# A change to a kernel

A Trainium2 kernel in Tile. Each change is traced through the code before it is run; then its result is given, and at the end why.

## The inputs

From the reference program:

~~~python
kernel_name = 'mk_adj_preln_d2_adj_256_fd6e89'
def setup_inputs(seed: int = 0):
    np.random.seed(seed)
    _w = jnp.asarray
    def _rec_inputs():
        import jax
        import jax.numpy as jnp
        _gk = jax.random.key(seed)
        x = -0.0002928 + 1 * jax.random.normal(jax.random.fold_in(_gk, 1), (16, 1024, 256), jnp.float32)
        _a = jax.random.bernoulli(jax.random.fold_in(_gk, 2), 0.0078125, (1024, 1024))
        _a = jnp.logical_or(_a, jnp.swapaxes(_a, -1, -2))
        _a = jnp.logical_or(_a, jnp.eye(1024, dtype=bool))
        _af = _a.astype(jnp.float32)
        _af = _af * jax.random.uniform(jax.random.fold_in(_gk, 3), (1024, 1024), jnp.float32, 0.05, 5.06092)
        adj = _af
        return x, adj
    x, adj = _rec_inputs()
    def _L0_gnn_setup():
        import jax, jax.numpy as jnp
        import numpy as np
        HEADS = 4
        key = jax.random.key(seed)
        k1, k2, k3 = jax.random.split(key, 3)
        B, N, C = (16, 1024, 256)
        x = jax.random.normal(k1, (B, N, C), dtype=jnp.float32)
        para = jnp.ones((1, C, 32, 32), dtype=jnp.float32)
        adj = jax.random.normal(k2, (N, N), dtype=jnp.float32)
        kv_w = jax.random.normal(k3, (C, 2 * C), dtype=jnp.float32) * 0.02
        return {'x': x, 'para': para, 'adj': adj, 'kv_w': kv_w}
    _L0_gnn_all = _L0_gnn_setup()
    _L0_gnn_in = {k: v for k, v in _L0_gnn_all.items() if k in ('para', 'kv_w', )}
    del _L0_gnn_all
    def _L1_gnn_setup():
        import jax, jax.numpy as jnp
        import numpy as np
        EPS = 1e-05
        def _batchnorm(x, gamma, beta):
            mu = jnp.mean(x, axis=0)
            var = jnp.var(x, axis=0)
            return (x - mu) * jax.lax.rsqrt(var + EPS) * gamma + beta
        key = jax.random.key(seed)
        ks = jax.random.split(key, 4)
        b, n, d, h, o = (32, 2048, 256, 512, 256)
        features = jax.random.normal(ks[0], (b, n, d), dtype=jnp.float32)
        A = jax.random.uniform(ks[1], (n, n), dtype=jnp.float32)
        lim1 = float(np.sqrt(6.0 / (d + h)))
        W1 = jax.random.uniform(ks[2], (h, d), minval=-lim1, maxval=lim1, dtype=jnp.float32)
        b1 = jnp.zeros((h,), jnp.float32)
        lim2 = float(np.sqrt(6.0 / (h + o)))
        W2 = jax.random.uniform(ks[3], (o, h), minval=-lim2, maxval=lim2, dtype=jnp.float32)
        b2 = jnp.zeros((o,), jnp.float32)
        g1 = jnp.ones((h,), jnp.float32)
        be1 = jnp.zeros((h,), jnp.float32)
        g2 = jnp.ones((o,), jnp.float32)
        be2 = jnp.zeros((o,), jnp.float32)
        return {'features': features, 'A': A, 'W1': W1, 'b1': b1, 'g1': g1, 'be1': be1, 'W2': W2, 'b2': b2, 'g2': g2, 'be2': be2}
    _L1_gnn_all = _L1_gnn_setup()
    _L1_gnn_in = {k: v for k, v in _L1_gnn_all.items() if k in ('W1', 'b1', 'g1', 'be1', 'W2', 'b2', 'g2', 'be2', )}
    del _L1_gnn_all
    return {
        "x": x,
        "adj": adj,
        "L0_gnn_para": _L0_gnn_in["para"],
        "L0_gnn_kv_w": _L0_gnn_in["kv_w"],
        "L1_gnn_W1": _L1_gnn_in["W1"],
        "L1_gnn_b1": _L1_gnn_in["b1"],
        "L1_gnn_g1": _L1_gnn_in["g1"],
        "L1_gnn_be1": _L1_gnn_in["be1"],
        "L1_gnn_W2": _L1_gnn_in["W2"],
        "L1_gnn_b2": _L1_gnn_in["b2"],
        "L1_gnn_g2": _L1_gnn_in["g2"],
        "L1_gnn_be2": _L1_gnn_in["be2"],
    }
~~~

## The kernel

This version passes the check below. Parts that the changes do not touch are left out, as marked.

~~~python
import math
from contextlib import ExitStack
import concourse.bass as bass
import concourse.tile as tile
from concourse import mybir
from concourse.bass import ts
from concourse.masks import make_identity
from concourse._compat import with_exitstack
F32 = mybir.dt.float32
AF = mybir.ActivationFunctionType
ALU = mybir.AluOpType
AX = mybir.AxisListType
PSUM = bass.MemoryType.PSUM
DRAM = bass.MemoryType.DRAM
P = 128
# ... lines 16 to 39 left out
):
    nc = tc.nc
    B, N, C = x.shape
    HD = C // HEADS
    F1 = W1.shape[0]
    NC = N // P
    CC = C // P
    FC = F1 // P
    NH = N // 512
    TT = B * N // 512
    SCALE = (1.0 + 1e-06) / (math.sqrt(HD) + 1e-06)
    const = ctx.enter_context(tc.tile_pool(name="fconst", bufs=1))
    dram = ctx.enter_context(tc.tile_pool(name="fdram", bufs=1, space=DRAM))
# ... lines 53 to 59 stand in the diff
    z1_d = [dram.tile([P, FC, 512], F32, tag=f"fz1_{t}", name=f"fz1_{t}") for t in range(TT)]
    ident = const.tile([P, P], F32, tag="ident", name="f_ident")
    make_identity(nc, ident)
# ... lines 63 to 72 left out
    lasting = ctx.enter_context(tc.tile_pool(name="flasting", bufs=1))
# ... lines 74 to 79 left out
    class BatchNorm:
        def __init__(self, st, n, gamma, beta, name, offset=None):
            self.st, self.gamma, self.beta, self.offset = st, gamma, beta, offset
            self.mv = const.tile([P, n, 2], F32, tag=f"{name}_mv", name=f"f_{name}_mv")
            one = lambda k: const.tile([P, n], F32, tag=f"{name}_{k}", name=f"f_{name}_{k}")
            self.var, self.rstd, self.ms = one("var"), one("rstd"), one("ms")
            self.s, self.t = one("s"), one("t")
        def invert(self, f0, f1, triples=None):
            for f in range(f0, f1):
                nc.vector.bn_aggr(
                    self.mv[:, f, :],
                    self.st[:, f, :, :].rearrange("p t s -> p (t s)")
                    if triples is None
                    else triples,
                )
            at = slice(f0, f1)
            nc.vector.tensor_scalar_add(self.var[:, at], self.mv[:, at, 1], EPS)
            nc.gpsimd.tensor_tensor(
                self.rstd[:, at], self.var[:, at], mhalf[:, : f1 - f0], ALU.pow
            )
            if self.offset is not None:
                mean = self.mv[:, at, 0]
                nc.vector.tensor_add(mean, mean, self.offset[:, at])
                nc.vector.tensor_sub(mean, self.offset[:, at], mean)
        def affine(self, f0, f1):
            at = slice(f0, f1)
            nc.vector.tensor_mul(self.s[:, at], self.rstd[:, at], self.gamma[:, at])
            if self.offset is not None:
                for f in range(f0, f1):
                    one = slice(f, f + 1)
# ... lines 110 to 122 left out
    def relu_on(z, f2):
        for i in range(2):
            f = f2 + i
            nc.scalar.activation(
# ... lines 127 to 129 left out
                bias=bn1.t[:, f : f + 1],
                scale=bn1.s[:, f : f + 1],
# ... lines 132 to 142 left out
    with ExitStack() as stage:
        ps_s = stage.enter_context(tc.tile_pool(name="fps_s", bufs=3, space=PSUM))
        big = stage.enter_context(tc.tile_pool(name="fbig", bufs=1))
        two = stage.enter_context(tc.tile_pool(name="ftwo", bufs=2))
        w4 = stage.enter_context(tc.tile_pool(name="fw4", bufs=5))
        pp = stage.enter_context(tc.tile_pool(name="fpp", bufs=NC))
        ow = stage.enter_context(tc.tile_pool(name="fow", bufs=1))
        small = stage.enter_context(tc.tile_pool(name="fsmall", bufs=2))
        st1 = big.tile([P, FC, TT, 6], F32, tag="st1", name="f_st1")
        bn1.st = st1
        def load_x(b, step=NC):
# ... lines 154 to 159 left out
        adj_t = []
# ... lines 161 to 172 left out
        class Norm:
# ... lines 174 to 204 left out
            def stats(self, c0, c1):
                for c in range(c0, c1):
                    nc.vector.bn_stats(self.st[:, c, :], self.xt[:, c, :])
                for c in range(c0, c1):
                    nc.vector.bn_aggr(self.mv[:, c, :], self.st[:, c, :])
            def invert(self, c0=0, c1=NC):
                at = slice(c0, c1)
                nc.vector.tensor_scalar_add(self.var[:, at], self.mv[:, at, 1], EPS)
                nc.gpsimd.tensor_tensor(
                    self.rstd[:, at], self.var[:, at], mhalf[:, : c1 - c0], ALU.pow
                )
# ... lines 216 to 225 left out
            def relu(self, c0, c1, shifts=True):
# ... lines 227 to 230 left out
                for c in range(c0, c1):
                    nc.scalar.activation(
# ... lines 233 to 235 left out
                        bias=self.shift[:, c : c + 1],
                        scale=self.rstd[:, c : c + 1],
                        accum_out=None if self.sums is None else self.sums[:, c : c + 1],
                    )
        norms, hs, sums_of, cols, rows, ws = {}, {}, {}, {}, {}, {}
        def prepare_start(b):
            sums_of[b] = small.tile([P, NC], F32, tag="sums", name=f"f_sums_{b}")
# ... lines 243 to 248 left out
        def prepare_row(b):
# ... lines 250 to 271 left out
            w = w4.tile([P, N], F32, tag="w4", name="f_w_0_0")
            for g in range(NH):
                at = slice(512 * g, 512 * (g + 1))
                nc.scalar.activation(
                    w[:, at], first[:, at], AF.Abs, bias=cols[0][:, 0:1], scale=0.5 / C
# ... lines 277 to 279 left out
            for g in range(NH):
                at = slice(512 * g, 512 * (g + 1))
                nc.vector.scalar_tensor_tensor(
                    w[:, at], w[:, at], 1.0, adj_t[0][:, at], ALU.subtract, ALU.mult
                )
            ws[0, 0] = w
        def weights(b, c):
            differences(b, c)
            masked(b, c)
        def differences(b, c, w=None):
            if w is None:
                w = w4.tile([P, N], F32, tag="w4", name=f"f_w_{b}_{c}")
            nc.scalar.activation(
                w, rows[b], AF.Abs, bias=cols[b][:, c : c + 1], scale=0.5 / C
# ... lines 294 to 299 stand in the diff
        hTs = {}
        def turn_h(b, queue=nc.gpsimd):
            hTs[b] = []
            for d in range(CC):
                t = pp.tile([P, 4, NC, 32], F32, tag="acc", name=f"f_hQ_{b}_{d}", bufs=2)
                nc.vector.transpose(
                    t.rearrange("p k c r -> p c k r"),
                    hs[b][:, :, ts(d, P)].rearrange("p c (k i) -> p c k i", k=4),
                )
                to = pp.tile([P, N], F32, tag="p", name=f"f_hT_{b}_{d}")
                for a in range(4):
                    for k in range(4):
                        queue.dma_start(
                            to[ts(k, 32), ts(a, 32 * NC)],
                            t[ts(a, 32), k].rearrange("i c r -> i (c r)"),
                        )
                hTs[b].append(to)
        def graph(b, between):
            gps = [ps_s.tile([P, N], F32, tag="s", name=f"f_gps_{b}_{d}") for d in range(CC)]
            hT = None
            para_t = []
            for c in range(NC):
                for step in between.get(c, ()):
                    step()
                if c == 5:
                    for d in range(CC):
                        t = w4.tile([P, N], F32, tag="w4", name=f"f_para_{b}_{d}")
# ... lines 327 to 344 left out
            kT = big.tile([P, CC, N], F32, tag="kT", name=f"f_kT_{b}")
            qT = big.tile([P, CC, N], F32, tag="qT", name=f"f_qT_{b}")
# ... lines 347 to 352 left out
            for d in range(CC):
# ... lines 354 to 363 left out
                nc.scalar.copy(kT[:, d, :], ps)
                queries(d)
            for step in values(b, hT, v):
                step()
            return qT, kT, v
        def values(b, hT, v):
            copies = []
            for c4 in range(0, NC, 4):
# ... lines 372 to 380 left out
                        )
                copies.append(
# ... lines 383 to 392 stand in the diff
        def pair_sums(b, n0, n1):
            n = n1 - n0
            a = h_pairs(b, n0, n1)
            t = pp.tile([P, 4, 2, P], F32, tag="p", name=f"f_gs_{b}_{n0}")
            s1, s2, s3, s4 = (t[:, q, :n] for q in range(4))
            nc.vector.tensor_sub(s3, a(0, 0), a(1, 0))
            nc.vector.tensor_add(s1, a(1, 0), a(1, 1))
            nc.vector.tensor_sub(s2, s1, a(0, 0))
            nc.vector.tensor_sub(s4, a(0, 1), s2)
            nc.gpsimd.dma_start(
                gs_d[b][:, 4 * n0 : 4 * n1].rearrange("p (s n) q -> p s n q", s=4), t[:, :, :n]
            )
        def turn_h_aside(b):
            for d in range(CC):
                t = pp.tile([P, 4, NC, 32], F32, tag="p", name=f"f_hQ_{b}_{d}")
                nc.vector.transpose(
                    t.rearrange("p k c r -> p c k r"),
                    hs[b][:, :, ts(d, P)].rearrange("p c (k i) -> p c k i", k=4),
                )
                to = hT_d[b][d].rearrange("(k i) n -> i k n", k=4)
                for a in range(4):
                    nc.gpsimd.dma_start(
                        to[:, :, ts(a, 32 * NC)],
                        t[ts(a, 32)].rearrange("i k c r -> i k (c r)"),
# ... lines 417 to 441 stand in the diff
                nc.sync.dma_start(t, hT_d[b][d])
# ... lines 443 to 461 stand in the diff
            def make_t1(n):
                t1[n] = part_w(n, 0, 1)
                nc.vector.tensor_sub(t1[n], t1[n], part_w(n, 0, 0))
            def make_t2(n):
                nc.vector.tensor_sub(t2[n], part_w(n, 1, 1), t1[n])
            def make_t4(n):
                t4[n] = part_w(n, 1, 0)
                nc.vector.tensor_sub(t4[n], t4[n], t2[n])
            x = ps_t.tile([P, 512], F32, tag="t", name=f"f_gpsx_{b}")
            m7 = ps_o.tile([P, 512], F32, tag="o", name=f"f_gps7_{b}")
            c_of = {(d, g): gps[d][:, ts(g, 512)] for d in range(CC) for g in range(NH)}
            def one(ps, left, right, n, more=True, fresh=False):
                nc.tensor.matmul(
                    ps,
                    left,
                    right,
                    start=fresh and n == 0,
                    stop=(n == PAIRS - 1),
                    skip_group_check=more,
                )
# ... lines 482 to 559 stand in the diff
            kt1 = part(0, 1)
            nc.vector.tensor_sub(kt1, kt1, part(0, 0))
            nc.vector.tensor_sub(kt4, part(1, 0), kt2)
            norm.shifts(0, 4)
            nc.vector.tensor_add(room[:, 3], room[:, 1], m7)
# ... lines 565 to 571 stand in the diff
            class Seven:
                def __init__(self, name, n, c, turned):
# ... lines 574 to 582 left out
                def product(self, m):
                    w = lambda i, k: kvw_t[:, k, ts(2 * self.n + i, P)]
                    s = lambda q: sums[:, self.n, q]
                    left, right = {
# ... lines 587 to 589 left out
                        4: (w(1, 1), kt4),
                        5: (s(0), kt1),
                        6: (s(1), kt2),
                        7: (s(2), kt3),
                    }[m]
                    ps, more = self.ps["x" if m in (1, 3, 5, 6) else m], m in (3, 5, 6)
                    if not self.turned:
                        nc.tensor.matmul(
                            ps, left, right, start=not more, stop=True, skip_group_check=more
                        )
                        return
                    for n in range(4):
                        nc.tensor.matmul(
                            ps[:, n],
                            right[:, ts(n, P)],
                            left,
                            start=not more and n == 0,
# ... lines 607 to 611 left out
                def add(self, i, j, m):
# ... lines 613 to 618 left out
            V.add(0, 0, 2)
# ... lines 620 to 622 left out
            for d in range(CC):
                nc.vector.tensor_mul(qT[:, d, :], both(d), qT[:, d, :])
            V.product(7)
            V.product(5)
            V.copy(1, 1)
# ... lines 628 to 633 stand in the diff
            norm.invert(4, NC)
            V.product(4)
            V.product(3)
            V.copy(0, 1)
            V.add(1, 0, 4)
            K = Seven("k", 0, lambda i, j: kT[:, i, ts(j, 512)], False)
# ... lines 640 to 643 left out
            K.add(0, 0, 2)
# ... lines 645 to 650 left out
            if last:
                for step in todo:
                    step()
# ... lines 654 to 660 left out
            def late():
                K.add(1, 0, 7)
                K.add(1, 1, 7)
                K.add(1, 0, 4)
            if last:
                late()
# ... lines 667 to 676 stand in the diff
                    for e in range(2):
                        rows_e = slice(e * HD, (e + 1) * HD)
                        nc.tensor.matmul(
                            ps[:, e, :],
                            kT[rows_e, pair, ts(m, P)],
                            qT[rows_e, pair, ts(g, 512)],
# ... lines 683 to 685 left out
                    p = pp.tile([P, 2, 512], F32, tag="p", name=f"f_p_{b}_{s}_{m}")
                    nc.scalar.activation(p, ps, AF.Exp)
                    p_of[s, m] = p
                    if m == 1:
                        acc = pp.tile(
                            [P, 2, 512], F32, tag="acc", name=f"f_acc_{b}_{s}", bufs=2
                        )
                        nc.vector.tensor_add(acc, p_of[s, 0], p)
                        acc_of[s] = acc
                    elif m == 3:
                        odd = ow.tile([P, 2, 16, 32], F32, tag="sums", name=f"f_sums_{b}_{s}")
# ... lines 697 to 702 left out
                    if m == 5 and within:
                        within()
# ... lines 705 to 710 stand in the diff
                nc.vector.transpose(
                    t.rearrange("p e j i -> p (e j i)"),
                    acc_of.pop(s).rearrange("p e q -> p (e q)"),
                )
                if pair == 0:
                    red_of[g] = small.tile(
                        [P, HEADS // 2, 2, 16], F32, tag="red", name=f"f_red_{b}_{g}", bufs=1
                    )
                nc.vector.tensor_reduce(red_of[g][:, pair], t, AX.X, ALU.add)
            def values(s):
                g, pair = steps[s]
                o_of[s] = ps_o.tile([P, 512], F32, tag="o", name=f"f_o_{b}_{s}")
                for m in range(NC):
                    p = p_of.pop((s, m))
# ... lines 725 to 732 left out
                if pair == 0:
                    oT_of[g] = ow.tile(
# ... lines 735 to 740 left out
            def finish(g):
                kept = {}
                def collect():
# ... lines 744 to 748 left out
                def invert():
                    t = small.tile([32, HEADS // 2, 2, 16], F32, tag="rec", name=f"f_rec_{b}_{g}")
                    every = t.rearrange("p h e j -> p (h e j)")
                    nc.vector.tensor_reduce(every, kept["parts"], AX.X, ALU.add)
                    nc.vector.reciprocal(every, every)
                    nc.vector.tensor_tensor(most, most, every, ALU.max)
                    nc.vector.tensor_tensor(least, least, every, ALU.min)
                    kept["rec"] = t
                def spread():
                    t = small.tile([P, HEADS // 2, 4, 4], F32, tag="recs", name=f"f_recs_{b}_{g}")
                    for a in range(4):
                        nc.scalar.copy(
                            t[ts(a, 32)].rearrange("p h j c -> p h c j"),
                            kept["rec"][:, :, a // 2].rearrange("p h (c j) -> p h c j", c=4),
                        )
                    kept["recs"] = t
                def scale():
                    oT = oT_of.pop(g)
                    blocks = oT.rearrange("p h j c i -> p (h j c) i")
                    nc.vector.tensor_mul(
                        blocks,
                        blocks,
                        kept["recs"]
                        .rearrange("p h j c -> p (h j c)")
                        .unsqueeze(2)
                        .to_broadcast([P, 16 * HEADS // 2, 32]),
                    )
                    t = ow.tile(
                        [P, HEADS // 2, 4, 4, 32],
                        F32,
                        tag="att" if g == 0 else "oT",
                        name=f"f_att_{b}_{g}",
                        bufs=1 if g == 0 else 2,
                    )
                    for a in range(4):
                        for j in range(4):
                            nc.sync.dma_start(
                                t[ts(j, 32), :, a].rearrange("r h c i -> r h (c i)"),
                                oT[ts(a, 32), :, j].rearrange("r h c i -> r h (c i)"),
                            )
                    kept["att"] = t
                def add():
                    here = xr[b][:, 4 * g : 4 * g + 4, :].rearrange("p c (h i) -> p c h i", i=32)
                    nc.vector.tensor_add(
                        here, here, kept["att"].rearrange("p h a c i -> p c (h a) i")
                    )
                return [collect, invert, spread, scale, add]
            first = finish(0)
            collect, invert, spread, scale, add = first
            for i in range(len(steps)):
# ... lines 799 to 811 stand in the diff
        def third_tiles(b, k):
            return [
                pp.tile([P, 2, 512], F32, tag="p", name=f"f_t{k}_{b}_{i}") for i in range(KH // 2)
            ]
        def make_thirds(b):
            made = [third_tiles(b, k) for k in range(3)]
            for i in range(KH // 2):
# ... lines 819 to 821 left out
                nc.vector.tensor_sub(made[1][i], b22, b12)
                nc.vector.tensor_sub(b12, b12, b11)
                nc.vector.tensor_sub(made[0][i], b22, b12)
                nc.vector.tensor_sub(made[2][i], made[0][i], b21)
            for k in range(3):
# ... lines 827 to 835 stand in the diff
        def h_part(h1, i, k):
            return h1[:, KH * k : KH * (k + 1), ts(i, P)]
        def sums_of_h(b, h1):
            def pair_of_sums(n):
                return pp.tile([P, 2, KH, P], F32, tag="acc", name=f"f_hs{n}_{b}", bufs=2)
            a = lambda i, k: h_part(h1, i, k)
            s12, s34 = pair_of_sums(1), pair_of_sums(3)
            s1, s2, s3, s4 = s12[:, 0], s12[:, 1], s34[:, 0], s34[:, 1]
# ... lines 844 to 846 left out
            nc.vector.tensor_sub(s4, a(0, 1), s2)
            return s1, s2, s3, s4
        def linear1(b, h1, thirds, between, made=None):
            def a(i, k):
                return h_part(h1, i, k)
            s1, s2, s3, s4 = made or sums_of_h(b, h1)
            def product(ps, left, right, more=False):
                for m in range(KH):
                    nc.tensor.matmul(
                        ps,
                        left[:, m, :],
# ... lines 858 to 870 left out
            else:
                spare = [
                    t[:, i]
                    for t in (
                        ow.tile([P, 2, 512], F32, tag="oT", name=f"f_u{n}_{b}", bufs=2)
# ... lines 876 to 881 left out
            agg = [
                w4.tile([P, CC, 512], F32, tag="w4", name=f"f_aggT_{b}_{g}") for g in range(NH)
# ... lines 884 to 900 left out
            m4 = new(4)
# ... lines 902 to 909 left out
        def make_w1_sums():
            t = pp.tile([P, 4, FH * P], F32, tag="p", name="f_w1s")
            s1, s2, s3, s4 = (t[:, n, :] for n in range(4))
# ... lines 913 to 917 left out
        def make_key_sums():
            t = pp.tile([P, 8, P], F32, tag="acc", name="f_kvs", bufs=2)
            for n in range(2):
                s1, s2, s3, s4 = (t[:, 4 * n + q] for q in range(4))
# ... lines 922 to 933 left out
            t4 = pp.tile([P, 2, 512], F32, tag="acc", name=f"f_zt4_{b}", bufs=2)
# ... lines 935 to 953 left out
            def both(ps):
                return [ps[:, i, :] for i in range(FH)]
            c = {
                (i, j): w4.tile([P, FH, 512], F32, tag="w4", name=f"f_z1_{b}_{i}{j}")
# ... lines 958 to 973 left out
            def stats(i, j):
                for n in range(FH):
                    nc.vector.bn_stats(st1[:, FH * i + n, NH * b + j, :], c[i, j][:, n, :])
# ... lines 977 to 1012 left out
                z = w4.tile([P, 2, 512], F32, tag="w4", name=f"f_z1_{t}_{f2}")
# ... lines 1014 to 1148 left out
        with tc.manual_schedule(engines={ENG.PE, ENG.Activation, ENG.DVE, ENG.Pool, ENG.SP}):
            BY_VECTOR = 6
            HALF = NC // 2
            sums_of[0] = small.tile([P, NC], F32, tag="sums", name="f_sums_0")
# ... lines 1153 to 1173 left out
            w1n = w4.tile([P, FC, C], F32, tag="w4", name="f_w1n")
# ... lines 1175 to 1178 left out
            qkv = graph(
                0,
                {
# ... lines 1182 to 1195 left out
                    3: [
                        lambda: weights(0, 5),
# ... lines 1198 to 1200 left out
                    4: [
                        lambda: weights(0, 6),
                        lambda: weights(0, 7),
# ... lines 1204 to 1214 left out
            )
            make_w1_sums()
            make_key_sums()
# ... lines 1218 to 1227 stand in the diff
                        hooks[3].append(roots)
                else:
# ... lines 1230 to 1248 stand in the diff
                }
                if b == 0:
                    scale = [lambda m=m: scale_adj(m) for m in range(NC)]
                    between[3].insert(0, roots_row)
# ... lines 1253 to 1267 stand in the diff
                        thirds = make_thirds(b)
                if b + 2 < B:
                    made = None
                    if b > 0:
                        made = sums_of_h(b, norm.h)
                        todo.pop(0)()
                    linear1_all(
                        b,
                        norm.h,
                        thirds,
# ... lines 1278 to 1284 stand in the diff
                    kept_h = norm.h
                    again(b + 1)
                else:
                    w2T = lasting.tile([P, FC, C], F32, tag="w2T", name="f_w2T")
# ... lines 1289 to 1301 stand in the diff
                            ps = pool.tile([P, 2, CC, P], F32, tag=tag, name=f"f_w2ps_{n}")
                            for d in range(2):
                                for f in range(CC):
# ... lines 1305 to 1308 left out
                                w2T[:, 2 * n : 2 * n + 2, :].rearrange("p d c -> p (d c)"),
                                ps.rearrange("p d f q -> p (d f q)"),
                            )
# ... lines 1312 to 1318 stand in the diff
                        pass
                    made = []
                    linear1_all(
                        b - 1,
                        kept_h,
                        thirds,
# ... lines 1325 to 1327 left out
                        lambda: made.extend(sums_of_h(b, norm.h)),
                    )
                    linear1_all(b, norm.h, thirds, nothing, nothing, nothing, made=made)
    with ExitStack() as stage:
        io = stage.enter_context(tc.tile_pool(name="fio", bufs=NH * (AHEAD - 3) + 1))
        big = stage.enter_context(tc.tile_pool(name="fbig2", bufs=1))
        xts = {}
        HOMES = [(io, "x1", None)] * NH
        def load_x1(b, homes=None, places=None):
            xts[b] = []
            for h in range(NH):
# ... lines 1339 to 1348 left out
        with tc.manual_schedule(engines={ENG.PE, ENG.Activation, ENG.DVE, ENG.Pool, ENG.SP}):
# ... lines 1350 to 1368 left out
            def stats(t, c):
                nc.vector.bn_stats(st2[:, c, t, :], place(t, c))
            sums = lasting.tile([P, 4, 2, P], F32, tag="w2n", name="f_w2s")
# ... lines 1372 to 1416 left out
                def m1(self):
                    self.x = bank(f"f_zx_{self.p}", ps_x)
                    self.mult(self.x, a(0, 0), self.b[0, 0], True)
                def m2(self):
                    ps = bank(f"f_zm2_{self.p}")
                    self.mult(ps, a(0, 1), self.b[1, 0], True)
                    self.add(0, 0, ps)
                def m6(self):
                    self.mult(self.x, sums[:, 1], self.t2)
# ... lines 1426 to 1430 left out
                def m3(self):
                    self.mult(self.x, sums[:, 3], self.b[1, 1])
                def m4(self):
                    self.mult(self.m, a(1, 1), self.t4)
# ... lines 1435 to 1449 left out
            def plain(t, ps, f2):
                for c in range(CC):
                    product(ps[c], t, c, f2)
# ... lines 1453 to 1584 left out
            def finish(b, c):
                if b + 1 < B:
                    ready[b, c] = z2[:, c, b, :]
                    scaled(ready[b, c], ready[b, c], c, by_scalar(b, c))
                else:
                    ready[b, c] = io.tile([P, N], F32, tag="x1", name=f"f_zo_{c}")
                    for g in range(NH):
                        scaled(ready[b, c][:, ts(g, 512)], last[g, c], c, by_scalar(b, c))
# ... lines 1593 to 1677 left out
):
    nc = tc.nc
    B, N, C = x.shape
    HD = C // HEADS
    F1 = W1.shape[0]
    NC = N // P
    CC = C // P
    FC = F1 // P
    NH = N // 512
    TT = B * N // 512
    SCALE = (1.0 + 1e-06) / (math.sqrt(HD) + 1e-06)
    const = ctx.enter_context(tc.tile_pool(name="const", bufs=1))
    dram = ctx.enter_context(tc.tile_pool(name="dram", bufs=1, space=DRAM))
    ps_s = ctx.enter_context(tc.tile_pool(name="ps_s", bufs=2, space=PSUM))
# ... lines 1692 to 1723 left out
    with ExitStack() as stage:
        big = stage.enter_context(tc.tile_pool(name="big", bufs=1))
        two = stage.enter_context(tc.tile_pool(name="two", bufs=2))
        w4 = stage.enter_context(tc.tile_pool(name="w4", bufs=3))
        pp = stage.enter_context(tc.tile_pool(name="pp", bufs=8))
        ptp = stage.enter_context(tc.tile_pool(name="ptp", bufs=3))
        small = stage.enter_context(tc.tile_pool(name="small", bufs=3))
# ... lines 1731 to 1735 left out
        adj_t = big.tile([P, NC, N], F32, tag="adj", name="adj_t")
# ... lines 1737 to 1742 left out
        w1n = w4.tile([P, FC, C], F32, tag="w4", name="w1n")
# ... lines 1744 to 1750 left out
        def layernorm_relu(xt, name, sums=None):
# ... lines 1752 to 1775 left out
            sums = small.tile([P, NC], F32, tag="sums", name=f"sums_{b}")
# ... lines 1777 to 1798 left out
                w = w4.tile([P, N], F32, tag="w4", name=f"w_{b}_{c}")
# ... lines 1800 to 1813 left out
            kT = big.tile([P, CC, N], F32, tag="kT", name=f"kT_{b}")
# ... lines 1815 to 1826 left out
            qT = big.tile([P, CC, N], F32, tag="qT", name=f"qT_{b}")
# ... lines 1828 to 1844 left out
        def scores(b, pair, quarter, j, qT, kT, group):
            c = 2 * quarter + j
            for e in range(2):
                rows = slice(e * HD, (e + 1) * HD)
                s = ps_s.tile([P, N], F32, tag="s", name=f"s_{b}_{pair}_{c}_{e}")
                for g in range(NH):
                    nc.tensor.matmul(
                        s[:, ts(g, 512)],
                        qT[rows, pair, ts(c, P)],
                        kT[rows, pair, ts(g, 512)],
                        start=True,
                        stop=True,
                    )
                i = 2 * j + e
                nc.vector.tensor_reduce(
                    group["nmax"][:, i : i + 1], s, AX.X, ALU.max, negate=True
                )
                p = pp.tile([P, N], F32, tag="p", name=f"p_{b}_{pair}_{c}_{e}")
                nc.scalar.activation(
                    p,
                    s,
                    AF.Exp,
                    bias=group["nmax"][:, i : i + 1],
                    accum_out=group["sums"][:, i : i + 1],
                )
                group["p"][i] = p
# ... lines 1871 to 1922 left out
                aggT = w4.tile([P, CC, 512], F32, tag="w4", name=f"aggT_{b}_{g}")
# ... lines 1924 to 1936 left out
                    z = w4.tile([P, 2, 512], F32, tag="w4", name=f"z1_{t}_{f2}")
# ... lines 1938 to 1973 left out
        drow = w4.tile([P, N], F32, tag="w4", name="drow")
# ... lines 1975 to 2000 left out
                    "sums": small.tile([P, 4], F32, tag="psum", name=f"psum_{b}_{n}"),
# ... lines 2002 to 2019 left out
    with ExitStack() as stage:
        big = stage.enter_context(tc.tile_pool(name="big2", bufs=1))
# ... lines 2022 to 2052 left out
        s2, t2 = batchnorm_affine(st2, CC, g2_t, be2_t, "bn2")
# ... lines 2054 to 2078 left out
def kernel(**inputs):
# ... lines 2080 to 2086 left out
    for name in _INS:
        a = _np.ascontiguousarray(inputs[name])
        arrays[f"in_{name}_dram"] = a
        args.append(nc.dram_tensor(f"in_{name}_dram", a.shape, _mybir.dt.from_np(a.dtype), kind="ExternalInput").ap())
    for i, (shape, dtype) in enumerate(_OUTS):
        dt = _mybir.dt.from_np(_np.dtype(dtype))
        args.append(nc.dram_tensor(f"out_{i}_dram", shape, dt, kind="ExternalOutput").ap())
# ... lines 2094 to 2098 left out
~~~

## The check

Each version is built for the chip and then run in the instruction-level simulator with its race detector on. The run must end, and the outputs must be finite and agree with the reference within bounds. A version can fail by a data race, a semaphore race, a deadlock, NaN or inf, wrong values, a read of memory that it has not written, or a refusal by the build. The simulator fills memory that was never written with NaN and refuses most reads of bytes that still belong to an earlier tile. Tile gives a tile its slot at its first write; tiles of one tag take their slots in the order in which the code first writes them, while other ready work may be reordered; a deadlock over slots is found when the kernel is built.

## Change 1, to the kernel above

~~~diff
--- before.py
+++ after.py
@@ -53,7 +53,7 @@
     x1_d = [dram.tile([N, C], F32, tag=f"fx1_{b}", name=f"fx1_{b}") for b in range(B)]
     row_d = [dram.tile([N], F32, tag=f"frow_{b}", name=f"frow_{b}") for b in range(B)]
     hT_d = [dram.tile([CC, P, N], F32, tag=f"fhT_{b}", name=f"fhT_{b}") for b in range(B)]
-    gs_d = [dram.tile([P, 12, P], F32, tag=f"fgs_{b}", name=f"fgs_{b}") for b in range(B)]
+    gs_d = [dram.tile([P, 4 * NC // 2, P], F32, tag=f"fgs_{b}", name=f"fgs_{b}") for b in range(B)]
     w1s_d = dram.tile([P, 4, FC * P // 2], F32, tag="fw1s", name="fw1s")
     kvs_d = dram.tile([P, 8, P], F32, tag="fkvs", name="fkvs")
     t_d = [dram.tile([P, 4, 512], F32, tag=f"ft_{k}", name=f"ft_{k}") for k in range(3)]
@@ -294,6 +294,12 @@
             )
             nc.scalar.activation(w, w, AF.Tanh)
             ws[b, c] = w
+        def masked_aside(b, c):
+            now = small.tile([P, 1], F32, tag="now", name=f"f_now_{b}_{c}")
+            nc.vector.memset(now, -1.0)
+            w = ws[b, c]
+            nc.scalar.activation(w, w, AF.Identity, bias=now)
+            nc.gpsimd.tensor_mul(w, w, adj_t[c])
         def masked(b, c):
             w = ws[b, c]
             nc.vector.scalar_tensor_tensor(w, w, 1.0, adj_t[c], ALU.subtract, ALU.mult)
@@ -383,10 +389,9 @@
                     lambda c4=c4, ps=ps: nc.scalar.copy(v[:, c4 : c4 + 4, :], ps)
                 )
             return copies
-        PLAIN = 2
-        PAIRS = (NC - PLAIN) // 2
+        PAIRS = NC // 2
         def h_pairs(b, n0, n1):
-            view = hs[b][:, PLAIN + 2 * n0 : PLAIN + 2 * n1, :].rearrange(
+            view = hs[b][:, 2 * n0 : 2 * n1, :].rearrange(
                 "p (n k) c -> p n k c", k=2
             )
             return lambda i, k: view[:, :, k, ts(i, P)]
@@ -417,25 +422,17 @@
                     )
         def graph_seven(b, left, norm, load_more, last):
             gps = [ps_s.tile([P, N], F32, tag="s", name=f"f_gps_{b}_{d}") for d in range(CC)]
-            add0, collect, invert, spread, scale, add1 = left
-            h = hs[b]
-            def plain(c):
-                w = ws.pop((b, c))
-                for d in range(CC):
-                    for g in range(NH):
-                        nc.tensor.matmul(
-                            gps[d][:, ts(g, 512)],
-                            h[:, c, ts(d, P)],
-                            w[:, ts(g, 512)],
-                            start=(c == 0),
-                            stop=(c == PLAIN - 1),
-                        )
-            w7 = pp.tile([P, N], F32, tag="acc", name=f"f_w_{b}_7", bufs=2)
-            rest = pp.tile([P, 2, 512], F32, tag="acc", name=f"f_kt4_{b}", bufs=2)
-            sums_h = ow.tile([P, 4, 2, P], F32, tag="sums", name=f"f_gs_{b}")
-            sums_c = rest[:, 0].rearrange("p (s q) -> p s q", s=4)
+            collect, invert, spread, scale, add1 = left
+            for c in range(4):
+                assert (b, c) in ws
+            w4th = w4.tile([P, N], F32, tag="w4", name=f"f_w_{b}_4")
+            w5th = pp.tile([P, N], F32, tag="acc", name=f"f_w_{b}_5", bufs=2)
+            rest = pp.tile([P, 2, 4, P], F32, tag="acc", name=f"f_gsr_{b}", bufs=2)
+            sums_h = ow.tile([P, 4, 2, P], F32, tag="att", name=f"f_gs_{b}")
+            later = [pp.tile([P, N], F32, tag="p", name=f"f_w_{b}_{c}") for c in (6, 7)]
             nc.sync.dma_start(sums_h, gs_d[b][:, 0:8].rearrange("p (s n) q -> p s n q", s=4))
-            nc.sync.dma_start(sums_c, gs_d[b][:, 8:12])
+            sums_r = rest.rearrange("p n s q -> p (n s) q").rearrange("p (s n) q -> p s n q", s=4)
+            nc.sync.dma_start(rest.rearrange("p n s q -> p (n s) q"), gs_d[b][:, 8:16])
             hT = []
             for d in range(CC):
                 t = pp.tile([P, N], F32, tag="p", name=f"f_hT_{b}_{d}")
@@ -443,19 +440,19 @@
                 hT.append(t)
             qT = big.tile([P, CC, N], F32, tag="qT", name=f"f_qT_{b}")
             nc.sync.dma_start(qT, para_v)
-            load_more()
+            load_more(0, 2)
             kT = big.tile([P, CC, N], F32, tag="kT", name=f"f_kT_{b}")
             v = big.tile([P, NC, C], F32, tag="v", name=f"f_v_{b}")
             room = kT.rearrange("p d (h k) -> p (d h) k", h=2)
             diffs = v.rearrange("p (n k) c -> p n (k c)", n=4)
             a = h_pairs(b, 0, PAIRS)
             def s_of(q):
-                return [sums_h[:, q, n] for n in range(2)] + [sums_c[:, q]]
+                return [sums_h[:, q, n] for n in range(2)] + [sums_r[:, q, n] for n in range(2)]
             s1, s2, s3, s4 = (s_of(q) for q in range(4))
             def part_w(n, k, j):
-                return ws[b, PLAIN + 2 * n + k][:, ts(j, 512)]
-            t2 = [diffs[:, 2 * n] for n in range(2)] + [room[:, 3]]
-            t3 = [diffs[:, 2 * n + 1] for n in range(2)] + [room[:, 1]]
+                return ws[b, 2 * n + k][:, ts(j, 512)]
+            t2 = [diffs[:, 0], diffs[:, 2], room[:, 3], diffs[:, 3]]
+            t3 = [diffs[:, 1], diffs[:, 3], room[:, 1], diffs[:, 1]]
             t1, t4 = [None] * PAIRS, [None] * PAIRS
             def make_t3(n):
                 nc.vector.tensor_sub(t3[n], part_w(n, 1, 1), part_w(n, 0, 1))
@@ -482,78 +479,80 @@
             def m1(n):
                 one(x, a(0, 0)[:, n], part_w(n, 0, 0), n, False, True)
             def m2(n):
-                one(c_of[0, 0], a(0, 1)[:, n], part_w(n, 1, 0), n)
+                one(c_of[0, 0], a(0, 1)[:, n], part_w(n, 1, 0), n, False, True)
             def m3(n):
-                one(c_of[0, 1], s4[n], part_w(n, 1, 1), n)
+                one(c_of[0, 1], s4[n], part_w(n, 1, 1), n, False, True)
             def m4(n):
-                one(c_of[1, 0], a(1, 1)[:, n], t4[n], n)
+                one(c_of[1, 0], a(1, 1)[:, n], t4[n], n, False, True)
             def m5(n):
                 one(x, s1[n], t1[n], n)
             def m6(n):
                 one(x, s2[n], t2[n], n)
             def m_7(n):
                 one(m7, s3[n], t3[n], n, False, True)
-            differences(b, 2)
-            differences(b, 3)
-            differences(b, 4)
-            masked(b, 2)
-            masked(b, 3)
+            for n in range(2):
+                m1(n)
+            for n in range(2):
+                m2(n)
+            for n in range(2):
+                m3(n)
+            differences(b, 4, w4th)
+            differences(b, 5, w5th)
             collect()
-            invert()
-            masked(b, 4)
-            plain(0)
-            differences(b, 5)
-            make_t3(0)
-            make_t1(0)
-            make_t2(0)
-            spread()
-            masked(b, 5)
-            plain(1)
-            differences(b, 6)
-            differences(b, 7, w7)
-            m1(0)
-            m2(0)
-            make_t4(0)
-            m3(0)
-            m_7(0)
-            m1(1)
-            make_t3(1)
-            masked(b, 6)
-            m2(1)
-            m4(0)
-            m_7(1)
-            m3(1)
-            make_t1(1)
-            make_t2(1)
+            differences(b, 6, later[0])
+            differences(b, 7, later[1])
             sums = big.tile([P, 2, 4, P], F32, tag="row", name=f"f_kvs_{b}")
             nc.sync.dma_start(sums.rearrange("p m n q -> p (m n) q"), kvs_d)
-            scale()
-            masked(b, 7)
+            for n in range(2):
+                make_t3(n)
+                make_t1(n)
+                make_t2(n)
+            make_t4(0)
+            make_t4(1)
+            masked(b, 4)
+            masked(b, 5)
+            masked(b, 6)
+            m_7(0)
+            m_7(1)
+            m4(0)
+            m4(1)
             m1(2)
+            m2(2)
+            m1(3)
             nc.scalar.copy(room[:, 0], x)
             make_t3(2)
             make_t1(2)
             make_t2(2)
-            m2(2)
+            masked(b, 7)
+            m_7(2)
+            m3(2)
             m6(0)
             m6(1)
-            make_t4(1)
+            m2(3)
+            invert()
+            spread()
             make_t4(2)
-            m_7(2)
-            m3(2)
+            make_t3(3)
+            make_t1(3)
+            make_t2(3)
+            make_t4(3)
+            scale()
+            m3(3)
+            m4(2)
             m6(2)
+            m_7(3)
+            m6(3)
             nc.scalar.copy(room[:, 2], x)
-            m4(1)
-            m4(2)
+            m4(3)
             for n in range(PAIRS):
                 m5(n)
             nc.scalar.copy(room[:, 1], x)
-            add0()
             norm.stats(0, 4)
             norm.invert(0, 4)
             nc.vector.tensor_add(room[:, 2], room[:, 2], m7)
-            t23 = ow.tile([P, 2, 512], F32, tag="att", name=f"f_kt23_{b}")
-            kt2, kt3, kt4 = t23[:, 0], t23[:, 1], rest[:, 1]
+            t23 = ow.tile([P, 2, 512], F32, tag="sums", name=f"f_kt23_{b}")
+            kt4 = pp.tile([P, 2, 512], F32, tag="acc", name=f"f_kt4_{b}", bufs=2)[:, 0]
+            kt2, kt3 = t23[:, 0], t23[:, 1]
             part = lambda k, j: hT[k][:, ts(j, 512)]
             nc.vector.tensor_sub(kt3, part(1, 1), part(0, 1))
             nc.vector.tensor_add(kt2, kt3, part(0, 0))
@@ -565,7 +564,7 @@
             both = lambda d: room[:, 2 * d : 2 * d + 2].rearrange("p n k -> p (n k)")
             for d in range(CC):
                 nc.vector.tensor_add(both(d), both(d), gps[d])
-            for c in range(PLAIN, NC):
+            for c in range(NC):
                 ws.pop((b, c))
             def relu_queries(d):
                 nc.scalar.activation(qT[:, d, :], qT[:, d, :], AF.Relu, scale=-SCALE)
@@ -628,6 +627,7 @@
             add1()
             leave(b - 1)
             arrive(b + 1)
+            load_more(2, 3)
             V.add(1, 0, 7)
             V.add(1, 1, 7)
             norm.stats(4, NC)
@@ -667,10 +667,10 @@
             else:
                 todo.insert(0, late)
             return (qT, kT, v), todo
-        def attention(b, qT, kT, v, hooks):
+        def attention(b, qT, kT, v, hooks, aside):
             steps = [(g, pair) for g in range(NH) for pair in range(HEADS // 2)]
             p_of, acc_of, odd_of, oT_of, o_of, red_of = {}, {}, {}, {}, {}, {}
-            def scores(s, within=None, before_last=()):
+            def scores(s, within=None, before_last=(), after_last=()):
                 g, pair = steps[s]
                 for m in range(NC):
                     ps = ps_s.tile([P, 2, 512], F32, tag="s", name=f"f_s_{b}_{s}_{m}")
@@ -705,6 +705,8 @@
                 for step in before_last:
                     step()
                 nc.vector.tensor_add(acc_of[s], acc_of[s], flat)
+                for step in after_last:
+                    step()
             def partial(s):
                 g, pair = steps[s]
                 t = odd_of.pop(s)
@@ -799,13 +801,18 @@
                 scores(
                     i,
                     collect if i == 2 else None,
-                    [*hooks.get(i, ()), *([invert, spread] if i == 2 else [])],
+                    [
+                        *([add] if i == 3 else []),
+                        *hooks.get(i, ()),
+                        *([invert, spread] if i == 2 else []),
+                    ],
+                    aside.get(i, ()),
                 )
                 partial(i)
                 if i == 2:
                     scale()
                 values(i)
-            return [add] + finish(1)
+            return finish(1)
         KH = NC // 2
         def block(k, j):
             return ahatT[:, KH * k : KH * (k + 1), ts(j, 512)]
@@ -827,9 +834,9 @@
                 for i in range(KH // 2):
                     nc.sync.dma_start(t_d[k][:, 2 * i : 2 * i + 2, :], made[k][i])
             return made
-        def load_thirds(b):
-            made = [third_tiles(b, k) for k in range(3)]
-            for k in range(3):
+        def load_thirds(b, k0=0, k1=3):
+            made = {k: third_tiles(b, k) for k in range(k0, k1)}
+            for k in range(k0, k1):
                 for i in range(KH // 2):
                     nc.sync.dma_start(made[k][i], t_d[k][:, 2 * i : 2 * i + 2, :])
             return made
@@ -1218,10 +1225,14 @@
             prepare_row(1)
             diagonal()
             for b in range(B):
-                hooks = {}
+                hooks, aside = {}, {}
                 if b + 1 < B:
-                    for c in range(2):
-                        hooks.setdefault(c, []).append(lambda c=c: weights(b + 1, c))
+                    for c in range(2 if b == 0 else 4):
+                        if b == 0:
+                            hooks.setdefault(c, []).append(lambda c=c: weights(b + 1, c))
+                            continue
+                        hooks.setdefault(c, []).append(lambda c=c: differences(b + 1, c))
+                        aside[c] = [lambda c=c: masked_aside(b + 1, c)]
                     if b == 0:
                         for m in range(NC):
                             hooks.setdefault(m // 2, []).append(lambda m=m: column_sums(m))
@@ -1230,19 +1241,19 @@
                     hooks[0] = [lambda norm=norm: norm.relu(4, NC, False)]
                     w2n = lasting.tile([P, CC, F1], F32, tag="w2n", name="f_w2n")
                     nc.sync.dma_start(w2n, W2.rearrange("(c p) f -> p c f", p=P))
-                left = attention(b, *qkv, hooks)
+                left = attention(b, *qkv, hooks, aside)
                 def more(c):
                     return lambda: weights(b + 1, c)
                 norm = Norm(xr[b], f"b{b}")
                 between = {
                     0: [
-                        lambda: turn_h(b + 1), more(2), left[0], left[1], left[2], more(3),
-                        left[3], left[4], more(4),
+                        lambda: turn_h(b + 1), more(2), left[0], left[1], more(3),
+                        left[2], left[3], more(4),
                     ],
                     1: [more(5)],
                     2: [more(6), lambda: norm.stats(0, 4)],
                     3: [more(7)],
-                    4: [left[5], lambda: norm.stats(4, NC), norm.invert],
+                    4: [left[4], lambda: norm.stats(4, NC), norm.invert],
                     6: [lambda: norm.relu(0, 4)],
                     "late": [lambda: norm.relu(4, 6), lambda: norm.relu(6, NC)],
                     8: [lambda: leave(b), lambda: arrive(b + 2)],
@@ -1253,15 +1264,15 @@
                     between[4] = scale[:3] + between[4] + [scale[3]]
                 if b + 1 < B:
                     more_loads = {}
-                    def load_more():
+                    def load_more(k0, k1):
                         if 0 < b < B - 2:
-                            more_loads["thirds"] = load_thirds(b)
+                            more_loads.update(load_thirds(b, k0, k1))
                     if b == 0:
                         qkv = graph(b + 1, between)
                         todo = []
                     else:
                         qkv, todo = graph_seven(b + 1, left, norm, load_more, b + 2 == B)
-                        thirds = more_loads.get("thirds")
+                        thirds = more_loads
                     if b == 0:
                         for step in scale[4:]:
                             step()
@@ -1278,7 +1289,7 @@
                         lambda: ([step() for step in todo], prepare_start(b + 2)),
                         lambda: (prepare_end(b + 2), pair_sums(b + 2, 0, 2)),
                         lambda: (prepare_row(b + 2), again(b + 1)),
-                        turning=lambda: (pair_sums(b + 2, 2, 3), turn_h_aside(b + 2)),
+                        turning=lambda: (pair_sums(b + 2, 2, 4), turn_h_aside(b + 2)),
                         made=made,
                     )
                 elif b + 1 < B:
@@ -1289,13 +1300,13 @@
                     def first():
                         norm.stats(0, 4)
                         norm.invert(0, 4)
+                        left[2]()
                         left[3]()
-                        left[4]()
                     def second():
                         norm.shifts(0, 4)
                         norm.relu(0, 4, False)
                     def third():
-                        left[5]()
+                        left[4]()
                         norm.stats(4, NC)
                         norm.invert(4, NC)
                         for n, (pool, tag) in enumerate(((ps_o, "o"), (ps_t, "t"))):
@@ -1312,7 +1323,7 @@
                         norm.shifts(4, NC)
                         norm.relu(4, NC, False)
                         leave(b)
-                    for step in left[:3]:
+                    for step in left[:2]:
                         step()
                     thirds = load_thirds(b)
                     def nothing():
~~~

### Trace

1. Hunks in order.
 - `gs_d` grows from 12 to 4*8//2 = 16 blocks of 128 per partition (DRAM).
 - New `masked_aside`: tag "now" in `small`, an ACT bias add, a Pool multiply.
 - `PLAIN` goes; `PAIRS` goes from 3 to 4; `h_pairs` starts at chunk 0.
 - `graph_seven` head: `plain` removed; weight tiles now in tags w4 / acc / p; `sums_h` moves to tag "att"; `rest` holds two more sets of sums; `t2`/`t3` are re-aliased.
 - Product body: `m2`, `m3`, `m4` become `fresh`; the order is rewritten; `t23` moves to "sums" and `kt4` to its own "acc" tile.
 - `ws.pop` over all 8 chunks; `load_more(2, 3)` later.
 - `attention`: `aside`, `after_last`, and `add` moved inside it; `left` has 5 entries.
 - `load_thirds` returns a dict by range.
 - Main loop: hooks for 4 chunks, new indices into `left`, `pair_sums(b + 2, 2, 4)`.

2. `gs_d`. `pair_sums(b+2, 0, 2)` writes blocks 0:8 and `pair_sums(b+2, 2, 4)` writes 8:16, each as `"p (s n) q -> p s n q", s=4`. `sums_h` reads 0:8 and `rest` reads 8:16, and `sums_r` regroups the same flat (s n) order. For q = 3, n = 1 the flat index is 7 on both sides. All 16 blocks are written before they are read.

3. `masked_aside`. Does it give the same value as `masked`? It computes w + (-1), then times `adj_t[c]`, which is (w - 1)*adj. `now` is set by `nc.vector.memset(now, -1.0)` before ACT reads it. Operands of the Pool multiply are SBUF tiles, which Pool may touch. On ACT it follows the eighth Exp; on DVE the memset follows the `acc` add. Neither waits on something later, so no cycle appears.

4. Tag w4, 5 slots. During attention b ≥ 1, hooks 0..3 write `ws[b+1, 0..3]`, four slots. `w4th` is the fifth. No sixth is asked for in the printed lines before those are read out. `rows` and `cols` for b+1 were already needed by `differences` in the old version at that time.

5. Tag "p", 8 slots. First-write order in `graph_seven`: `hT` 2, `load_more(0, 2)` 4, chunks 6 and 7 2, which totals 8. `load_more(2, 3)` wants 2 more. The `later` tiles are last read by `m4(3)` and `m5(3)`, written before it in PE order, so slots free up without depending on that load.

6. Tag "acc", 2 slots: `w5th` and `rest`. `kt4` is a third. It is first written after the `m5` loop; `w5th` was last read by `m4(2)`, which precedes. Closed.

7. Tags "att" and "sums". `sums_h` in "att" needs the g = 0 `att` tile released; its reader `add` now runs in `scores(3)`, before `graph_seven`. `t23` in "sums" follows the last odd tile, read by `partial(3)`. Shapes are all 4 KiB. Closed.

8. Aliases in `v`. `t2[3]` and `t3[1]` are both `diffs[:, 3]`; `t3[3]` and `t3[0]` are both `diffs[:, 1]`. `m_7(0)` and `m_7(1)` are issued before `make_t3(3)` and `make_t2(3)`, so Tile's tracked write-after-read orders them. `make_t4(n)` overwrites `part_w(n,1,0)` after `m2(n)` in every case (n = 0, 1 at the top; 2 and 3 later). `room[:, 1]` holds `t3[2]` until `m_7(2)`; the copy into it comes after the `m5` loop. Closed.

9. PSUM flags. `one` uses `start=fresh and n == 0`. `m1(0)` starts `x`; `m2(0)` starts `gps[0][:, 0:512]`; `m3(0)` starts `gps[0][:, 512:1024]`; `m4(0)` starts `gps[1][:, 0:512]`; `m_7(0)` starts `m7`. Each is a separate 2 KiB bank, so no start clears another group's bits; the Trainium skill's PSUM page gives the clearing as one bank by the written quadrants. `m5` and `m6` continue `x` after its earlier copies.

10. Who writes the fourth bank, `c_of[1, 1]` = `gps[1][:, 512:1024]`? In the old code `plain(0)` ran with `start=(c == 0)` over `for d in range(CC)` and `for g in range(NH)`, writing all four banks; `plain(1)` added to them. Now `plain` is removed. The dictionary still contains key (1, 1), but `m1`..`m_7` name only `x`, `m7`, `c_of[0, 0]`, `c_of[0, 1]` and `c_of[1, 0]`. This fits the algebra: the (1, 1) quarter is `room[:, 3]` = `room[:, 1]` + `m7`, with no product of its own.

11. Is that bank read? The lines kept in the change are `for d in range(CC):` and `nc.vector.tensor_add(both(d), both(d), gps[d])`. At d = 1, `both(1)` is `room[:, 2:4]`, 1024 columns, and `gps[d]` is the whole [P, 1024] tile. Columns 512 to 1023 are read. No slice excludes them.

12. Could an omitted line write it? The text of `graph_seven` from `gps = [...]` to this add is all printed: the diff hunks plus old lines 442, 462 to 481 and 560 to 564. None writes the second half of `gps[1]`. `collect()` has omitted lines but belongs to `finish(1)` of `attention` and has no access to this local `gps`. `spread` and `scale` are printed and write SBUF only.

13. What lies in those bytes? `gps[1]` takes one of the three "s" slots at its first write, `m4(0)`. The score tiles `f_s_{b}_{s}_{m}`, 32 of them per attention, passed through those slots, so the half still holds scores of an earlier tile. The simulator refuses that read. The first trip is b = 1's `graph_seven(2, ...)`, always reached, since b = 0 takes `graph`.

14. Remaining places. `left` indices: 5 entries, `left[:2]` collect and invert, `left[2]` and `left[3]` spread and scale, `left[4]` add; consistent. `thirds = more_loads` is a dict with keys 0..2; how `linear1` takes it apart stands in omitted lines, so nothing is concluded.

15. Weighing: slots, sums and aliases close. The read of the never-written `gps[1][:, 512:1024]` by the kept add occurs on every schedule and is certain. It would corrupt values if tolerated, but the simulator stops at the read itself. The forecast is a refused read of another tile's bytes.

Verdict before the run: it reads memory that it has not written, or goes out of bounds (chance of passing: 3 in 100).

### Result

The version read memory that it had not written, or went out of bounds.

~~~text
RuntimeError: Attempt to read data for psum tensor f_gps_2_1_1770 (id: 112) accessed memory that's potentially conflicting with
  - f_s_1_3_6_1723 (line 676, id: 108)
~~~

## Trying a fix

Steps 10 to 13 found it: `f_gps_2_1` is b = 2, d = 1, and `f_s_1_3_6`, given with line 676, is the score tile formerly in its slot. The add must take only `c_of[1, 0]`; clearing the fourth bank would merely feed a needless read.

~~~diff
--- before.py
+++ after.py
@@ -563,6 +563,6 @@
             nc.vector.tensor_add(room[:, 3], room[:, 1], m7)
             both = lambda d: room[:, 2 * d : 2 * d + 2].rearrange("p n k -> p (n k)")
-            for d in range(CC):
-                nc.vector.tensor_add(both(d), both(d), gps[d])
+            nc.vector.tensor_add(both(0), both(0), gps[0])
+            nc.vector.tensor_add(room[:, 2], room[:, 2], c_of[1, 0])
             for c in range(NC):
                 ws.pop((b, c))
~~~

Both halves of `gps[0]` are written by `m2` and `m3`, and `c_of[1, 0]` by `m4`, so every remaining read is covered. `room[:, 3]` is already complete as `room[:, 1] + m7`. No tile or slot is added, and the build had already accepted the slots. The remaining risk is a hidden fault in the aliased differences or the left-out lines; the recounted products and overwrite orders agree, so a pass is likely. Chance of passing: 88 in 100.

The patched version passed the check.

The run confirms that narrowing the d = 1 add to `c_of[1, 0]` is enough for the check, and that the build and the simulator accept the rest of the change. The patched version was not run on a chip. The patch cures the fault: the stale half is no longer added into `room[:, 3]`. It adds no tile or product and gives up no part of the change. The printed code shows no second place to mend.

## Why change 1 failed

The deciding rule is the check's stated refusal to read bytes of an earlier tile. Before the change, `plain(0)` protected the same add by writing all four banks with `start=(c == 0)`.

The values would be wrong on a chip too (not run): the Trainium skill's PSUM page says `first_mm` clears bits, not data, and only inside one bank, so stale scores would be added into `room[:, 3]`.

The trace in hindsight. The forecast was right. Steps 10 and 11 decided it, and both hold: four banks read, three written.

Left-out lines: step 3 takes `adj_t` as SBUF tiles without its definition; step 12 names only `collect()`, though the body of `norm.shifts` is left out as well. Step 14 left `thirds` open. The patched version passes with `adj_t`, the dict, slots and aliases unchanged, which settles those doubts for the simulator only. It no longer reads the fourth bank, so it does not show that `norm.shifts` leaves that bank unwritten; the refused read of the failing run does.

To carry over. When a change drops the product that started every bank of an accumulator tile, list which banks the remaining matmuls write and compare them with the columns each kept reader of that tile takes.
